# A change to a kernel

A Trainium2 kernel in raw Bass. Each change is traced through the code before it is run; then its result is given, and at the end why.

## The inputs

The reference program's inputs, by name, type and shape:

~~~text
x: float32 [16, 256, 512]
ctx_1024: float32 [16, 256, 512]
mask_Bx1x1xS2_if1: int32 [16, 1, 1, 256]
mask_BxS2_bk0: bool [16, 256]
L0_xattn_Wv: float32 [512, 512]
L0_xattn_bv: float32 [512]
L0_xattn_Wk: float32 [512, 512]
L0_xattn_bk: float32 [512]
L0_xattn_Wq: float32 [512, 512]
L0_xattn_bq: float32 [512]
L0_xattn_Wo: float32 [512, 512]
L0_xattn_bo: float32 [512]
L0_ffn_w_gate: float32 [2048, 512]
L0_ffn_w_up: float32 [2048, 512]
L0_ffn_w_down: float32 [512, 2048]
L1_xattn_ln_g: float32 [512]
L1_xattn_ln_b: float32 [512]
L1_xattn_Wq: float32 [512, 512]
L1_xattn_Wkv: float32 [512, 1024]
L1_xattn_Wo: float32 [512, 512]
L1_ffn_w_gate: float32 [8, 512]
L1_ffn_w1: float32 [8, 512, 256]
L1_ffn_w2: float32 [8, 256, 512]
L1_ffn_w3: float32 [8, 512, 256]
L1_ffn_sw1: float32 [512, 512]
L1_ffn_sw2: float32 [512, 512]
L1_ffn_sw3: float32 [512, 512]
L1_ffn_expert_bias: float32 [8]
~~~

## The kernel

This version passes the check below. Parts that the changes do not touch are left out, as marked.

~~~python
import concourse.bass as bass
from concourse import mybir
from contextlib import ExitStack
import math
F32 = mybir.dt.float32
F32R = mybir.dt.float32r
BF16 = mybir.dt.bfloat16
U32 = mybir.dt.uint32
ALU = mybir.AluOpType
ACT = mybir.ActivationFunctionType
AX = mybir.AxisListType
P = 128
BATCH, SEQ, DIM = 16, 256, 512
TOK = BATCH * SEQ
KC = DIM // P
# ... lines 16 to 18 left out
HI, LO = 0, 1
TERMS = ((HI, HI), (LO, HI), (HI, LO))
# ... lines 21 to 62 left out
class UnitOrder:
# ... lines 64 to 77 left out
    def count(self, kinds, u, el):
        def upto(n):
            return sum(v[0] in kinds for v, _ in self.order[:self.place[u, n] + 1])
# ... lines 81 to 90 left out
def attention_phase(nc, ctx, banks, tag, heads, x_in, ctx_in, mask_in, mask_value, x_out, w_views, q_bias, k_bias,
# ... lines 92 to 100 left out
    def sb(name, at, shape, dt=F32):
        return nc.alloc_sbuf_tensor_at(f"{tag}_{name}", shape, dt, offset=SB_BASE + at)
# ... lines 103 to 108 left out
    def sem(name):
        sems.append(ctx.enter_context(nc.semaphore(f"{tag}_{name}")))
        return sems[-1]
# ... lines 112 to 120 left out
    cT_odd = [placed(f"cT_odd{part}", [P, KC, SEQ], F32R) for part in (HI, LO)] if prior else None
# ... lines 122 to 140 left out
    rinv = small("rinv", [P, 4, 2 * QT])
    if prior:
        stage_q, stage_k, stage_v, stage_o = [sb(f"raw_{w}", (places[w] + 8) * KB, [P, KC * DIM])[:]
                                              for w in ("wq", "wk", "wv", "wo")]
    else:
        stage_q = probs[:, 2:4].rearrange("p s h t k -> p (s h t k)")
        stage_k = probs[:, 0:2].rearrange("p s h t k -> p (s h t k)")
        stage_v = vb[:].rearrange("p s t k -> p (s t k)")
        stage_o = pT[:].rearrange("p g h t k -> p (g h t k)")[:, 0:KC * DIM]
    bias_rows = sb("bias_rows", places["wo"] * KB, [P, KC, DIM]) if prior else None
    view_q, view_k, view_v, view_o = w_views
    MADE = ("Wq", "Wv", "Wk", "Wo") if prior else ("Wk", "Wq", "Wv", "Wo")
    WEIGHTS = {"Wv": (MADE.index("Wv"), view_v, stage_v, wv), "Wk": (MADE.index("Wk"), view_k, stage_k, wk),
               "Wq": (MADE.index("Wq"), view_q, stage_q, wq), "Wo": (MADE.index("Wo"), view_o, stage_o, wo)}
    s_bank, x_bank, pt_bank, o_bank = banks[0:4], banks[4:6], banks[6], banks[7]
    w_loaded = [sem(f"w_loaded{i}") for i in range(4)]
    (cols_loaded, ident_zero, consts_ready, w_gained, w_hi, w_lo, qbias_step, qbias_mm, cols_ready,
     x_loaded0, x_loaded1, c_loaded0, c_loaded1, m_loaded0, m_loaded1, r_loaded0, r_loaded1,
     stored0, stored1, bn_done, stats_ready, ln_step, xn_ready, mbias_ready, res_ready,
     x_done, hi_done, lo_done, v_done, s_done, ttr_done, exp_done, recip_done, even_normed, odd_normed,
     pt_done, even_out, odd_out, pv_done, othi_done, otlo_done, out_done) = [sem(s) for s in (
         "cols_loaded ident_zero consts_ready w_gained w_hi w_lo qbias_step qbias_mm cols_ready "
         "x_loaded0 x_loaded1 c_loaded0 c_loaded1 m_loaded0 m_loaded1 r_loaded0 r_loaded1 "
# ... lines 164 to 169 stand in the diff
    m_loaded, r_loaded, stored = (m_loaded0, m_loaded1), (r_loaded0, r_loaded1), (stored0, stored1)
    if QUADS == 4:
        SLOTS = [[["tc0"], ["o0a"], ["o0b"], ["tc1", "o1a", "o1b"]],
                 [["tx0", "v0a"], ["v0b"], ["tx1", "k0a"], ["k0b"]],
                 [["q0a"], ["q0b"], ["v1a"], ["v1b"]],
                 [["k1a"], ["k1b"], ["q1a"], ["q1b"]]]
    else:
        SLOTS = [[["tx0", "tx1"], ["k0a", "k0b"], ["q0a", "q0b"], ["o0a", "o0b"]],
                 [["o1a", "o1b"], ["k1a", "k1b"], ["q1a", "q1b", "v0a"], ["v0b", "v1a", "v1b"]]]
    BEHIND = ("o0", "o1")
    POOL_NORMS_EVEN = QUADS == 4
    def finished(parts):
# ... lines 182 to 188 stand in the diff
    NCOLS = sum(b is not None for b in (q_bias, k_bias, v_bias, ln_gain, ln_bias, out_bias))
    def last_batch(el):
        return isinstance(el.n, int) and el.n == batches - 1
    def quads_left(el, q):
        return (el.n - batches) * QUADS + q if isinstance(el.n, int) and el.n >= batches - 2 else None
    def bank_of(el, u):
        if u in BEHIND and last_batch(el):
            return {"o0": s_bank[0], "o1": pt_bank}[u]
        return x_bank[units.bank(u, el)]
    def owner(el, u):
        return el.plus(units.offset(u))
    def exists(el, u):
        n = el.n
        return not isinstance(n, int) or 0 <= n + units.offset(u) < batches
    def has_before(el):
        return not isinstance(el.n, int) or el.n > 0
    def next_quad(el, q):
        return (el, q + 1) if q + 1 < QUADS else (el.plus(1), 0)
    def quad_needs(q):
        return "q" + str(q // 2 if QUADS == 4 else q)
    PV_AFTER = {0: -1} if QUADS == 4 else {1: -1, 2: 0}
    def group_of(el, q, back):
        if hpg == 4:
            return (el, q - 1) if q > 0 else (el.plus(-1), GROUPS - 1)
        if back == 0:
            return el, 2 * q
        return (el, 2 * q - 1) if q > 0 else (el.plus(-1), GROUPS - 1)
    def feature_rows(u):
        bias = {"q": BQ, "k": BK}[u[0]]
        if (q_bias is None and not normed_twice) if u[0] == "q" else k_bias is None:
            bias = None
        return [2 * int(u[1]), 2 * int(u[1]) + 1], bias
    def slot_of(q, h):
        return 2 * (q % 2) + h // 2
    last = Element(0, batches - 1, batches)
    context_from = "v1" if prior else "tc1"
    gone = {"x": (xn_ready, batches * QT), "context": (x_done, units.count(ALL, context_from, last)),
            "xn": (x_done, units.count(ALL, "tx1", last)), "wv": (x_done, units.count(ALL, "v1", last)),
            "wk": (x_done, units.count(ALL, "k1", last)), "wq": (x_done, units.count(ALL, "q1", last)),
            "even q, k": (s_done, (batches - 1) * QUADS * S_SETS), "odd q, k": (s_done, batches * QUADS * S_SETS),
            "scores": (ttr_done, batches * heads * QT), "probs": (pt_done, batches * heads),
            "pT": (pv_done, batches * GROUPS), "o_bank": (otlo_done, batches * GROUPS),
            "values": (v_done, batches * QT), "work banks": (out_done, (batches - 1) * QT),
            "first scores bank": (out_done, batches * QT - 1), "all": (out_done, batches * QT)}
    made = {"rows": stored, "context": (kept_stored, batches * 32)}
    def turned_context(el, part):
        return cT_odd[part][:] if prior and el.par == 1 else cT[:, part]
    def load_weight(sp, name, half=None):
# ... lines 237 to 243 stand in the diff
            if b is not None:
                sp.dma_start(cols[:, n, :], b.rearrange("(k p) -> p k", p=P),
                             allow_slow_non_contiguous=True).then_inc(cols_loaded, 16)
        if out_bias is not None:
            sp.dma_start(bo_row[:], out_bias.rearrange("(a n) -> a n", a=1).broadcast_to([P, DIM])) \
              .then_inc(cols_loaded, 16)
    def load_first(sp, dst, src, par, done):
        sp.dma_start(dst, rows_of(src, Element(0, par, batches))).then_inc(done[par], 16)
    def load_masks(sp):
        for par in range(2):
            sp.dma_start(mraw[:, par], mask_in[par:par + 1, :].broadcast_to([P, SEQ])).then_inc(m_loaded[par], 16)
    def sync_between(sp, tile):
        if tile == 4:
            load_columns(sp)
        if 4 <= tile < 12:
            load_weight(sp, MADE[(tile - 4) // 2], (tile - 4) % 2)
        elif tile == 12:
            load_first(sp, cbuf[0][:], ctx_in, 0, c_loaded)
            sp.wait_ge(*prior.made["context"])
        elif tile == 13:
            load_masks(sp)
    def sync_beside(sp, tile):
        if tile == 29:
# ... lines 267 to 277 left out
    def sync(sp, beside=None):
        def load_kept(el):
            last_use = "k1" if isinstance(el.n, int) and el.n == 2 else "v1"
            if not isinstance(el.n, int) or el.n > 1:
                wait_apart(sp, x_done, units.count(ALL, last_use, el.plus(-2)))
            for part in (HI, LO):
                sp.dma_start(turned_context(el, part).bitcast(F32), kept[bass.ds(2 * el.n + part, 1)].rearrange("a p k n -> (a p) k n")) \
                  .then_inc(kept_loaded[el.par], 16)
        def keep(el):
            wait_apart(sp, lo_done, units.count(SPLIT, "tc1", el))
            for part in (HI, LO):
                sp.dma_start(kept[bass.ds(2 * el.n + part, 1)].rearrange("a p k n -> (a p) k n"), turned_context(el, part).bitcast(F32)) \
                  .then_inc(kept_stored, 16)
        def load(el):
            xs, cs = rows_of(x_in, el), None if prior else rows_of(ctx_in, el)
            ms = mask_in[bass.ds(el.n, 1), :].broadcast_to([P, SEQ])
            wait_apart(sp, xn_ready, (el.n - 1) * QT)
            sp.dma_start(xbuf[el.par][:], xs).then_inc(x_loaded[el.par], 16)
            if prior:
                load_kept(el)
            else:
                wait_apart(sp, x_done, units.count(ALL, "tc1", el.plus(-2)))
                sp.dma_start(cbuf[el.par][:], cs).then_inc(c_loaded[el.par], 16)
            wait_apart(sp, mbias_ready, el.n - 1)
            sp.dma_start(mraw[:, el.par], ms).then_inc(m_loaded[el.par], 16)
        def store(el):
            dst = rows_of(x_out, el)
            wait_apart(sp, out_done, (el.n + 1) * QT)
# ... lines 306 to 313 stand in the diff
            load_masks(sp)
            load_weight(sp, "Wo")
            load_first(sp, xbuf[1][:], x_in, 1, x_loaded)
            load_first(sp, cbuf[1][:], ctx_in, 1, c_loaded)
            load_first(sp, resb[:, 0], x_in, 0, r_loaded)
            keep(Element(0, 0, batches))
        else:
            for par in range(2):
                sp.wait_ge(*prior.made["all rows"][par])
            load_kept(Element(0, 1, batches))
        def iteration(el):
            if el.has(2):
                load(el.plus(2))
            if beside and last_batch(el.plus(1)):
                beside.sync_first(sp)
            nxt, prev = el.plus(1), el.plus(-1)
            if has_before(el):
                store(prev)
            if el.has(1):
                rs = rows_of(x_in, nxt)
                if has_before(el):
                    wait_apart(sp, stored[prev.par], prev.dma())
                sp.dma_start(resb[:, nxt.par], rs).then_inc(r_loaded[nxt.par], 16)
            if not prior and el.has(1):
# ... lines 338 to 357 left out
    def normalise(pool, el):
# ... lines 359 to 364 left out
        if not isinstance(el.n, int) or el.n > 0:
            wait_apart(pool, x_done, units.count(ALL, "tx1", el.plus(-1)))
# ... lines 367 to 381 left out
    def query_bias_rows(pool, step):
        if step == 0:
            pool.wait_ge(w_loaded[WEIGHTS["Wq"][0]], 16 * W_PIECES)
# ... lines 385 to 391 left out
        to, add = ((0, 1), (2, 3), (0, 2))[step - 2]
# ... lines 393 to 423 left out
            normalise(pool, Element(0, 1, batches))
        else:
            normalise(pool, Element(0, 1, batches))
            norm_probs(Element(0, 0, batches), 0, 0)
            norm_probs(Element(0, 0, batches), 0, 1)
        def iteration(el):
            for q in range(QUADS):
                ne, nq = next_quad(el, q)
                if QUADS == 4:
                    norm_probs(el, q, 1)
                if beside and quads_left(el, q):
                    beside.gpsimd_beside(pool, 2 * quads_left(el, q))
                for m in (range(2) if QUADS == 2 else range(1)) if nq > 0 or el.has(1) else ():
                    norm_probs(ne, nq, m)
                if beside and quads_left(el, q):
                    beside.gpsimd_beside(pool, 2 * quads_left(el, q) + 1)
                if q == QUADS // 2 - 1 and el.has(2):
                    normalise(pool, el.plus(2))
                if q == QUADS - 1 and out_bias is not None:
                    add_out_bias(el)
        if beside:
            beside.gpsimd_constants(pool)
        run_elements(pool, batches, iteration)
# ... lines 447 to 452 stand in the diff
        if name == "Wq" and normed_twice:
            act.wait_ge(w_gained, KC)
        nc.scalar.activation(w[:, HI].rearrange("p k n -> p (k n)"), stage, ACT.Copy).then_inc(w_hi, 1)
        if name == "Wo" and normed_twice:
            act.wait_ge(cols_ready, 1)
        if name == "Wq":
            act.wait_ge(cols_loaded, NCOLS * 16)
    def hi_of(act, el, u):
        if u[0] == "o":
            return
        act.wait_ge(x_done, units.count(ALL, u, el))
        src = bank_of(el, u)
        t = int(u[-1])
        if u[0] == "v":
            nc.scalar.activation(vb[:, el.par, t], src[:], ACT.Copy).then_inc(v_done, 1)
        elif u[0] == "t":
            dst = {"c": cT, "x": xnT}[u[1]]
            if u == "tc0":
                wait_for(act, kept_stored, el.n * 32)
            nc.scalar.activation(dst[:, HI, :, t * P:(t + 1) * P],
                                 src[:].rearrange("p (k n) -> p k n", k=KC), ACT.Copy) \
                .then_inc(hi_done, 1)
        else:
            dst = {"q": qT, "k": kT}[u[0]]
            fs, bias = feature_rows(u)
            if bias is None:
                nc.scalar.activation(dst[el.par][:, HI, fs[0]:fs[0] + 2].rearrange("p f n -> p (f n)"),
                                     src[:], ACT.Copy).then_inc(hi_done, 1)
            else:
                for m, f in enumerate(fs):
                    last = nc.scalar.activation(dst[el.par][:, HI, f], src[:, m * SEQ:(m + 1) * SEQ],
                                                ACT.Identity, bias=cols[:, bias, f:f + 1])
                last.then_inc(hi_done, 1)
    def gain_weight(act):
        n, _, stage, _ = WEIGHTS["Wq"]
        act.wait_ge(w_loaded[n], 16 * W_PIECES)
        act.wait_ge(cols_loaded, NCOLS * 16)
        act.wait_ge(qbias_step, KC)
        for k in range(KC):
            rows = stage[:, k * DIM:(k + 1) * DIM]
            nc.scalar.activation(rows, rows, ACT.Identity, scale=cols[:, GAIN, k:k + 1]).then_inc(w_gained, 1)
    def scalar_beside(act, tile):
        if tile == 9:
            gain_weight(act)
        elif 10 <= tile < 14:
            if tile == 13:
                bias_column(act)
            hi_of_weight(act, MADE[tile - 10])
    def scalar_units(act, part):
        for u in PROLOGUE[:2] if part == 0 else PROLOGUE[2:5]:
            hi_of(act, Element(0, 0, batches), u)
    def scalar(act, beside=None):
        def hi_of_slot(el, q, j):
            for u in finished(SLOTS[q][j]):
                if exists(el, u):
                    hi_of(act, owner(el, u), u)
# ... lines 509 to 518 left out
        def probs_out(el, q, j):
            h = 4 * q + j
            act.wait_ge(pt_done, el.n * heads + h + 1)
            nc.scalar.activation(pT[:, (h // hpg) % 2, h % hpg].rearrange("p t n -> p (t n)"),
                                 pt_bank[:], ACT.Copy).then_inc(odd_out, 1)
        def attn_hi(el, g):
            act.wait_ge(pv_done, el.n * GROUPS + g + 1)
            if v_bias is None:
                nc.scalar.activation(oT[el.par % OT_SETS][:, HI, g], o_bank[:, 0:SEQ], ACT.Copy).then_inc(othi_done, 1)
            else:
                nc.scalar.activation(oT[el.par % OT_SETS][:, HI, g], o_bank[:, 0:SEQ], ACT.Identity,
                                     bias=cols[:, BV, g:g + 1]).then_inc(othi_done, 1)
        def attn_hi_after(el, q, j):
            if j in PV_AFTER:
                ge, g = group_of(el, q, PV_AFTER[j])
                if ge is el or has_before(el):
                    attn_hi(ge, g)
        start = Element(0, 0, batches)
        if prior:
            hi_of(act, start, "q0")
            hi_of(act, start, "v0")
            exps(start, 0, 0)
            exps(start, 0, 1)
            hi_of(act, start, "v1")
            exps(start, 0, 2)
            exps(start, 0, 3)
            hi_of(act, start, "k1")
            hi_of(act, start, "q1")
# ... lines 547 to 559 stand in the diff
            exps(start, 0, 0)
            exps(start, 0, 1)
            hi_of(act, start, "v1")
            exps(start, 0, 2)
            exps(start, 0, 3)
            hi_of(act, start, "q1")
        def quad_of_16(el, q):
            ne, nq = next_quad(el, q)
            more = nq > 0 or el.has(1)
            if more:
                exps(ne, nq, 0)
            attn_hi_after(el, q, 0)
            hi_of_slot(el, q, 0)
            probs_out(el, q, 1)
            if more:
                exps(ne, nq, 1)
            hi_of_slot(el, q, 1)
            if more:
                exps(ne, nq, 2)
            hi_of_slot(el, q, 2)
            probs_out(el, q, 3)
            if more:
                exps(ne, nq, 3)
            hi_of_slot(el, q, 3)
# ... lines 584 to 586 left out
            if more:
                exps(ne, nq, 0)
            hi_of_slot(el, q, 0)
            probs_out(el, q, 1)
            attn_hi_after(el, q, 1)
            if more:
                exps(ne, nq, 1)
            hi_of_slot(el, q, 1)
            if more:
                exps(ne, nq, 2)
            attn_hi_after(el, q, 2)
            if more:
                exps(ne, nq, 3)
            hi_of_slot(el, q, 2)
            probs_out(el, q, 3)
            hi_of_slot(el, q, 3)
        def iteration(el):
            for q in range(QUADS):
                (quad_of_16 if QUADS == 4 else quad_of_8)(el, q)
                if beside and quads_left(el, q):
                    beside.scalar_beside(act, quads_left(el, q))
        run_elements(act, batches, iteration)
        attn_hi(Element(0, batches - 1, batches), GROUPS - 1)
    def lo_of_weight(dve, name, piece=None):
# ... lines 611 to 617 stand in the diff
        last.then_inc(w_lo, 1)
        if name == "Wq" and normed_twice:
            dve.wait_ge(cols_ready, 1)
        if name == "Wq":
            dve.wait_ge(cols_loaded, NCOLS * 16)
    def row_stats(dve, el):
        dve.wait_ge(x_loaded[el.par], el.dma())
        wait_for(dve, xn_ready, el.n * QT)
        for t in range(QT):
            nc.vector.bn_stats(stats[:, t], xbuf[el.par][:, t]).then_inc(bn_done, 1)
        wait_apart(dve, bn_done, (el.n + 1) * QT)
        for t in range(QT):
            last = nc.vector.bn_aggr(mv[:, t], stats[:, t])
        last.then_inc(stats_ready, 1)
    def mask_bias(dve, el):
        dve.wait_ge(m_loaded[el.par], el.dma())
        nc.vector.tensor_scalar(mbias[:, el.par], mraw[:, el.par], 0.0, mask_value,
                                ALU.is_equal, ALU.mult).then_inc(mbias_ready, 1)
    def rows_out(dve, el, t):
        if out_bias is None:
            dve.wait_ge(r_loaded[el.par], el.dma())
        else:
            dve.wait_ge(res_ready, (el.n + 1) * QT)
# ... lines 641 to 643 left out
    def lo_of(dve, el, u):
        if u[0] == "v":
            return
        t = int(u[-1])
        if u[0] == "o":
            rows_out(dve, el, t)
            return
        dve.wait_ge(hi_done, units.count(SPLIT, u, el))
        src = bank_of(el, u)
        if u[0] == "t":
            dst = {"c": cT, "x": xnT}[u[1]]
            cut = slice(t * P, (t + 1) * P)
            nc.vector.tensor_tensor(dst[:, LO, :, cut], src[:].rearrange("p (k n) -> p k n", k=KC),
                                    dst[:, HI, :, cut].bitcast(F32), ALU.subtract).then_inc(lo_done, 1)
            return
        dst = {"q": qT, "k": kT}[u[0]]
        fs, bias = feature_rows(u)
        if bias is None:
            hi, lo = (dst[el.par][:, part, fs[0]:fs[0] + 2].rearrange("p f n -> p (f n)")
                      for part in (HI, LO))
            nc.vector.tensor_tensor(lo, src[:], hi.bitcast(F32), ALU.subtract).then_inc(lo_done, 1)
        else:
            for m, f in enumerate(fs):
                last = nc.vector.scalar_tensor_tensor(
                    dst[el.par][:, LO, f], src[:, m * SEQ:(m + 1) * SEQ], cols[:, bias, f:f + 1],
                    dst[el.par][:, HI, f].bitcast(F32), ALU.add, ALU.subtract)
            last.then_inc(lo_done, 1)
    def vector_beside(dve, tile):
        if 12 <= tile < 28:
            lo_of_weight(dve, MADE[(tile - 12) // KC], (tile - 12) % KC)
        elif tile == 29:
            row_stats(dve, Element(0, 0, batches))
        elif tile == 30:
            mask_bias(dve, Element(0, 0, batches))
    def vector_units(dve):
        for u in PROLOGUE[:5]:
            lo_of(dve, Element(0, 0, batches), u)
    def vector(dve, beside=None):
# ... lines 682 to 705 left out
        def lo_of_slot(el, q, j):
            for u in finished(SLOTS[q][j]):
                if exists(el, u):
                    lo_of(dve, owner(el, u), u)
            if beside and QUADS == 2 and quads_left(el, q):
                beside.vector_slot(dve, quads_left(el, q), j)
        def attn_lo(el, g):
            dve.wait_ge(othi_done, el.n * GROUPS + g + 1)
            if v_bias is None:
                nc.vector.tensor_tensor(oT[el.par % OT_SETS][:, LO, g], o_bank[:, 0:SEQ], oT[el.par % OT_SETS][:, HI, g].bitcast(F32),
                                        ALU.subtract).then_inc(otlo_done, 1)
            else:
                nc.vector.scalar_tensor_tensor(oT[el.par % OT_SETS][:, LO, g], o_bank[:, 0:SEQ], cols[:, BV, g:g + 1],
                                               oT[el.par % OT_SETS][:, HI, g].bitcast(F32), ALU.add, ALU.subtract) \
                    .then_inc(otlo_done, 1)
        def attn_lo_after(el, q, j):
            if j in PV_AFTER:
                ge, g = group_of(el, q, PV_AFTER[j])
                if ge is el or has_before(el):
                    attn_lo(ge, g)
        start = Element(0, 0, batches)
        if prior:
            lo_of(dve, start, "q0")
            row_stats(dve, Element(0, 1, batches))
            for h in range(4):
                scores_out(start, 0, h)
            recip(start, 0, 0)
            lo_of(dve, start, "k1")
# ... lines 734 to 748 stand in the diff
            lo_of_weight(dve, "Wo")
            dve.wait_ge(mbias_ready, 1)
            for h in range(4):
                scores_out(start, 0, h)
            recip(start, 0, 0)
            row_stats(dve, Element(0, 1, batches))
            lo_of(dve, start, "q1")
        def lows_of_slot_behind(el, q, j):
            pe_el, pq = (el, q - 1) if q > 0 else (el.plus(-1), QUADS - 1)
            if q > 0 or has_before(el):
                for u in finished(SLOTS[pq][j]):
                    if exists(pe_el, u) and not (j == 2 and u[0] == "o"):
                        lo_of(dve, owner(pe_el, u), u)
        def quad_of_16(el, q):
            ne, nq = next_quad(el, q)
            more = nq > 0 or el.has(1)
            probs_out(el, q, 0)
            if beside and quads_left(el, q):
                beside.vector_scales(dve, quads_left(el, q))
            recip(el, q, 1)
            lows_of_slot_behind(el, q, 2)
            if q == 1:
                lows_of_slot_behind(el, q, 3)
# ... lines 772 to 787 left out
            for u in finished(SLOTS[q][2]):
                if u[0] == "o" and exists(el, u):
                    lo_of(dve, owner(el, u), u)
# ... lines 791 to 794 left out
            if q == 1 and el.has(2):
                row_stats(dve, el.plus(2))
        def quad_of_8(el, q):
# ... lines 798 to 823 left out
            if q == 0 and el.has(2):
                row_stats(dve, el.plus(2))
# ... lines 826 to 833 left out
        last = Element(0, batches - 1, batches)
# ... lines 835 to 847 left out
    def bank_free(pe, el, u):
# ... lines 849 to 856 left out
        if v is None:
            if prior:
                pe.wait_ge(*prior.gone["gate bank" if u == "tc0" else "up bank"])
# ... lines 860 to 871 left out
    def use(pe, el, u):
        part, u = (u[-1], u[:-1]) if u[-1] in "ab" else ("", u)
        halves = {"a": range(KC // 2), "b": range(KC // 2, KC), "": range(KC)}[part]
        if part != "b":
# ... lines 876 to 898 left out
        else:
            w = wq if u[0] == "q" else wk
            if u[0] == "q":
                pe.wait_ge(lo_done, units.count(SPLIT, "tx1", el))
            else:
                context_ready(pe, el, "tc1")
            for m, f in enumerate(feature_rows(u)[0]):
                if part == "ab"[1 - m]:
# ... lines 907 to 914 left out
        if part != "a":
# ... lines 916 to 919 left out
    def tensor_units(pe):
        pe.wait_ge(consts_ready, 2)
        for u in PROLOGUE[:5]:
            if u == "k0":
                pe.wait_ge(w_lo, 4)
            use(pe, Element(0, 0, batches), u)
    def tensor(pe, beside=None):
# ... lines 927 to 931 left out
        def scores(el, q):
            pe.wait_ge(lo_done, units.count(SPLIT, quad_needs(q), el))
            wait_for(pe, ttr_done, (el.n * QUADS + q) * 4 * QT)
            def products(t, hs):
                for a, b in TERMS:
                    for h in hs:
                        f = (4 * q + h) // hpg
                        r = slice((h % hpg) * hd, (h % hpg + 1) * hd)
# ... lines 940 to 957 left out
        def probs_v(el, g):
# ... lines 959 to 962 left out
            for kt in range(QT):
                for m in range(hpg):
                    c = slice(m * hd, (m + 1) * hd)
# ... lines 966 to 969 left out
        if prior:
            for u in PROLOGUE[5:7]:
# ... lines 972 to 974 left out
            for u in PROLOGUE[7:]:
                use(pe, Element(0, 0, batches), u)
        else:
            pe.wait_ge(consts_ready, 2)
            needs = {"k0": "Wk", "q0": "Wq", "v0": "Wv"}
            for u in PROLOGUE[:8]:
                if u in needs:
                    pe.wait_ge(w_lo, WEIGHTS[needs[u]][0] + 1)
                use(pe, Element(0, 0, batches), u)
            scores(Element(0, 0, batches), 0)
            for u in PROLOGUE[8:]:
                use(pe, Element(0, 0, batches), u)
            pe.wait_ge(w_lo, WEIGHTS["Wo"][0] + 1)
# ... lines 988 to 1009 left out
        last = Element(0, batches - 1, batches)
# ... lines 1011 to 1023 left out
def ternary_ffn_phase(nc, ctx, banks, tag, x_in, x_out, w_gate, w_up, w_down, prior, tiles=TOK // P):
# ... lines 1025 to 1030 left out
    SLICES = 4
    PIECES = 16
    SN = WN // SLICES
    def sb(name, at, shape, dt=F32):
        return nc.alloc_sbuf_tensor_at(f"{tag}_{name}", shape, dt, offset=SB_BASE + at)
    sems = []
    def sem(name):
        sems.append(ctx.enter_context(nc.semaphore(f"{tag}_{name}")))
        return sems[-1]
# ... lines 1040 to 1044 left out
    raw = [[sb(f"raw{n}_{c}", at * KB, [P, SN]) for c, at in enumerate(places)]
           for n, places in enumerate(((0, 8, 32, 40), (16, 24, 48, 56), (100, 108, 132, 140)))]
    tern = [[sb(f"tern{n}_{c}", at * KB, [P, SN], BF16) for c, at in enumerate(places)]
# ... lines 1048 to 1062 left out
    part = sb("part", smalls[0], [P, 3, DIM])
# ... lines 1064 to 1081 left out
    (s_loaded, w_abs, w_part, w_total, w_scale, w_rounded, w_integer, w_turned, w_out,
     consts_ready, ident_zero) = [sem(n) for n in (
         "s_loaded w_abs w_part w_total w_scale w_rounded w_integer w_turned w_out "
         "consts_ready ident_zero").split()]
    down_turned = [sem(f"down_turned{half}") for half in range(2)]
    w_loaded = [[sem(f"w_loaded{i}_{c}") for c in range(SLICES)] for i in range(3)]
    turns = []
    for n, dst in enumerate((wg, wu)):
        for half in range(IK // 8):
# ... lines 1091 to 1099 left out
    (const_ready, x_loaded0, x_loaded1, r_loaded0, r_loaded1, stored0, stored1, bn_done, stats_ready, ln_step,
     xn_ready, xmax_ready, xmax_step, xs_ready, x_round, xq_ready, tx_out0, tx_out1, th_out00, th_out01, th_out10, th_out11,
     g_done, silu_done, u_done,
     h_done, hmax_step, hpart_ready, hs_ready, hmax_ready, h_round, hq_ready, d_done, out_done) = [sem(n) for n in (
# ... lines 1104 to 1120 left out
    def load_slice(sp, n, c):
        view = (w_gate, w_up, w_down)[n].rearrange("(t p) c -> p t c", p=P)
        cut = view[:, :, c * DIM:(c + 1) * DIM] if n == 2 else view[:, 4 * c:4 * c + 4]
        sp.dma_start(raw[n][c][:].rearrange("p (t c) -> p t c", c=DIM), cut).then_inc(w_loaded[n][c], 16)
# ... lines 1125 to 1138 left out
    def sync_sums(sp, el):
        for i in pieces_of(el):
            wait_apart(sp, w_abs, i)
            for n, w in enumerate((w_gate, w_up, w_down.rearrange("r (h c) -> (r h) c", c=DIM))):
                sp.dma_start(part[:, n], w[bass.ts(i, P), :]).then_inc(s_loaded, 16)
# ... lines 1144 to 1179 left out
    def half_of_tile(half):
        return slice(half * HK * P, (half + 1) * HK * P)
    def number(el):
        return el.n if isinstance(el.n, int) else None
    def sync(sp, beside=None):
# ... lines 1185 to 1234 left out
    def rounded(pool, n, c):
        pool.wait_ge(w_scale, 3)
        wait_apart(pool, w_loaded[n][c], 16)
# ... lines 1238 to 1275 left out
    def gpsimd(pool, beside=None):
        def round_h(el):
            wait_apart(pool, hmax_step, el.n * 2 + 2)
            for half in range(HALVES):
                cut = half_of_tile(half)
                if not isinstance(el.n, int) or el.n > 1:
                    wait_apart(pool, hq_ready, (el.n - 2) * HALVES + half + 1)
                nc.gpsimd.tensor_scalar(hround[:, el.par, cut], hid[:, el.par, cut], hmax[:, el.par, 2:3], MAGIC,
# ... lines 1284 to 1299 left out
    def integer(act, n, c):
        act.wait_ge(w_rounded, n * SLICES + c + 1)
        wait_for(act, w_integer, PLACE_FREE[n * SLICES + c])
        if n < 2:
            nc.scalar.activation(tern[n][c][:], raw[n][c][:], ACT.Copy, bias=-MAGIC).then_inc(w_integer, 1)
# ... lines 1305 to 1320 left out
    def scalar(act, beside=None):
# ... lines 1322 to 1339 left out
        def integers_h(el, half):
# ... lines 1341 to 1343 left out
            cut = half_of_tile(half)
            nc.scalar.activation(hq[:, el.par, cut], hround[:, el.par, cut], ACT.Copy, bias=-MAGIC).then_inc(hq_ready, 1)
# ... lines 1346 to 1359 left out
    def vector_sums(dve, el, quad):
        pieces = pieces_of(el)
        for i in pieces[:1] if quad == 2 else pieces[1:] if quad == 3 else []:
            dve.wait_ge(s_loaded, i * 48 + 48)
            nc.vector.tensor_reduce(wsum[:, :, bass.ds(i, 1)], part[:], AX.X, ALU.add, apply_absolute_value=True) \
# ... lines 1365 to 1380 left out
    def row_stats(dve, el):
        dve.wait_ge(x_loaded[el.par], el.dma())
        wait_for(dve, ln_step, (el.n - 1) * 4)
        nc.vector.bn_stats(stats[:, el.par], xbuf[:, el.par]).then_inc(bn_done, 1)
        wait_apart(dve, bn_done, el.n + 1)
        nc.vector.bn_aggr(mv[:, el.par], stats[:, el.par]).then_inc(stats_ready, 1)
# ... lines 1387 to 1397 left out
    def vector_beside(dve, quad):
        if quad == -4:
            row_stats(dve, first[0])
            row_stats(dve, first[1])
# ... lines 1402 to 1415 left out
    def vector(dve, beside=None):
# ... lines 1417 to 1448 left out
        row_stats(dve, first[2])
        hidden(first[0], steady=False)
        row_stats(dve, first[3])
        def iteration(el):
# ... lines 1453 to 1457 left out
            if el.has(4):
                row_stats(dve, el.plus(4))
# ... lines 1460 to 1462 left out
    def turn(pe, numbers):
        for i in numbers:
            n, _, src = turns[i]
            pe.wait_ge(w_integer, n * SLICES + max(c for c, _ in src) + 1)
# ... lines 1467 to 1535 left out
def routed_ffn_phase(nc, ctx, banks, tag, x_in, out, w_gate, w1, w2, w3, sw1, sw2, sw3, expert_bias, prior, spent, cleared,
# ... lines 1537 to 1546 left out
    def sb(name, at, shape, dt=F32):
        return nc.alloc_sbuf_tensor_at(f"{tag}_{name}", shape, dt, offset=SB_BASE + at)
    sems = []
    def sem(name):
        sems.append(ctx.enter_context(nc.semaphore(f"{tag}_{name}")))
        return sems[-1]
# ... lines 1553 to 1560 left out
    raw = [[sb(f"raw{n}_{half}", at * KB, [P, 2, DIM]) for half, at in enumerate(places)]
# ... lines 1562 to 1566 left out
    ew13 = [[sb(f"{n}_{h}", at * KB, [P, EH, KC, HID]) for h, at in enumerate((0, 164))] for n in ("ew1", "ew3")]
# ... lines 1568 to 1606 left out
    lower_e, before = [small(n, [P, EXPERTS, EXPERTS]) for n in ("lower_e", "before")]
# ... lines 1608 to 1615 left out
    w_loaded = [sem(f"sw_loaded{n}") for n in range(3)]
    (x_loaded, r_loaded0, r_loaded1, stored0, stored1, gate_loaded, bias_loaded, e_loaded, ident_zero, zeros_ready,
     ident_ready, consts_step, consts_ready, fold_ready, gate_turned, gate_split, w_turned, w_hi, w_lo, bn_done,
# ... lines 1619 to 1622 left out
     first_stored) = [sem(n) for n in (
         "x_loaded r_loaded0 r_loaded1 stored0 stored1 gate_loaded bias_loaded e_loaded ident_zero zeros_ready "
         "ident_ready consts_step consts_ready fold_ready gate_turned gate_split w_turned w_hi w_lo bn_done "
# ... lines 1626 to 1632 left out
    last = Element(LAST // 2, LAST % 2, groups)
# ... lines 1634 to 1653 left out
        for i, (u, f, half) in enumerate(halves):
# ... lines 1655 to 1661 left out
    def load_raw(sp, n, w):
        view = w.rearrange("(t p) c -> p t c", p=P)
        for half in range(2):
            sp.dma_start(raw[n][half][:], view[:, 2 * half:2 * half + 2]).then_inc(w_loaded[n], 16)
# ... lines 1666 to 1725 left out
        run_elements(sp, groups, iteration, ahead=4)
# ... lines 1727 to 1767 left out
    def gpsimd(pool):
        def lo_h(g, f):
            wait_apart(pool, h_hi, g.n * KC + f + 1)
            nc.gpsimd.tensor_tensor(hidT[g.par][:, LO, f], hid[:, f % 2], hidT[g.par][:, HI, f].bitcast(F32),
                                    ALU.subtract).then_inc(h_lo, 1)
# ... lines 1773 to 1816 left out
    def hi_x(act, g, t):
        act.wait_ge(tx_done, g.n * TILES + t + 1)
        nc.scalar.activation(xnT[g.par][:, HI, :, t * P:(t + 1) * P],
                             t_bank[t][:].rearrange("p (k n) -> p k n", k=KC), ACT.Copy).then_inc(tx_hi, 1)
    def scalar_slot(act, quad, j):
        for i in TURNED.get((quad, j), ()):
# ... lines 1823 to 1826 left out
            nc.scalar.activation(sw[n][:, HI, k], turn_bank(i)[:], ACT.Copy).then_inc(w_hi, 1)
# ... lines 1828 to 1831 left out
    def scalar(act):
# ... lines 1833 to 1836 left out
        def hi_h(g, f):
# ... lines 1838 to 1840 left out
            nc.scalar.activation(hidT[g.par][:, HI, f], hid[:, f % 2], ACT.Copy).then_inc(h_hi, 1)
        def logits_out(g):
            act.wait_ge(lT_done, g.n + 1)
            wait_for(act, lg_done, g.n)
            nc.scalar.activation(logitsT[:], l_bank[0:64, :], ACT.Copy).then_inc(lT_out, 1)
# ... lines 1846 to 1848 left out
        def turned_onehot(i):
            wait_for(act, ab_done, 4 * (i - 1))
            act.wait_ge(ohT_done, i + 1)
            nc.scalar.activation(onehotT[:, i % 2], ohT_bank[:], ACT.Copy).then_inc(ohT_out, 1)
# ... lines 1853 to 1859 left out
        def iteration(g):
            if number(g) == LAST:
                for u, i, half in last_order():
# ... lines 1863 to 1871 left out
                    elif u == "end" and i == 0:
                        act.wait_ge(hsumT_done, 1)
                        act.wait_ge(zeros_again, 1)
                        for half in range(2):
                            nc.scalar.activation(
                                hsumT[:, :, 4 * half:4 * half + 4, 0:EXPERTS],
                                l_bank[:, 0:HK * P].rearrange("p (k c b n) -> p k c b n", k=HK, c=4, b=2)
                                [:, :, :, 0, half * EXPERTS:(half + 1) * EXPERTS], ACT.Copy).then_inc(hsumT_ready, 1)
                    elif u == "end" and i == 1:
                        act.wait_ge(fourths_done, 1)
                        nc.scalar.activation(fourths[:], ab_bank[0][:], ACT.Copy).then_inc(fourths_out, 1)
# ... lines 1883 to 1896 left out
            if number(g) == 0:
                act.wait_ge(table_done, 1)
                nc.scalar.activation(table[:], l_bank[:, 0:HID], ACT.Copy).then_inc(table_hi, 1)
        run_elements(act, groups, iteration)
    def row_stats(dve, g):
        dve.wait_ge(x_loaded, g.n * 16 + 16)
        wait_for(dve, ln_step, g.n * 4)
        for t in range(TILES):
            last_of = nc.vector.bn_stats(stats[:, t], xbuf[:, t])
        last_of.then_inc(bn_done, 1)
        wait_apart(dve, bn_done, g.n + 1)
        for t in range(TILES):
            last_of = nc.vector.bn_aggr(mv[:, t], stats[:, t])
        last_of.then_inc(stats_ready, 1)
    def lo_x(dve, g, t):
        dve.wait_ge(tx_hi, g.n * TILES + t + 1)
        part = xnT[g.par][:, :, :, t * P:(t + 1) * P]
        nc.vector.tensor_tensor(part[:, LO], t_bank[t][:].rearrange("p (k n) -> p k n", k=KC), part[:, HI].bitcast(F32),
                        ALU.subtract).then_inc(tx_lo, 1)
    def vector_slot(dve, quad, j):
        for i in TURNED.get((quad, j), ()):
            n, k = turns[i]
            dve.wait_ge(w_hi, i + 1)
            nc.vector.tensor_tensor(sw[n][:, LO, k], turn_bank(i)[:], sw[n][:, HI, k].bitcast(F32), ALU.subtract) \
                .then_inc(w_lo, 1)
        if (quad, j) == (-1, 1):
# ... lines 1923 to 1925 left out
            nc.vector.tensor_copy(gateT[:, :, HI, 0:EXPERTS], gate_in).then_inc(gate_split, 1)
            dve.wait_ge(gate_split, 1)
            nc.vector.tensor_tensor(gateT[:, :, LO, 0:EXPERTS], gate_in, gateT[:, :, HI, 0:EXPERTS].bitcast(F32),
                                    ALU.subtract).then_inc(gate_split, 1)
# ... lines 1930 to 1934 left out
    def vector_beside(dve, quad):
        if quad == -2:
            dve.wait_ge(cleared, 1)
            row_stats(dve, first[0])
# ... lines 1939 to 1946 left out
    def vector(dve):
# ... lines 1948 to 1977 left out
        def route(g):
# ... lines 1979 to 1985 left out
            V.tensor_tensor(expo[:], lg[:], over_experts(top[:]), ALU.subtract).then_inc(shifted, 1)
# ... lines 1987 to 2035 left out
        def rows_lo(i):
            for j in range(4):
                dve.wait_ge(hrow_hi, 4 * i + j + 1)
                V.scalar_tensor_tensor(hrow[:, i % 2, j, HID:2 * HID], act_a[:, i % 2, j],
                                       weight[:, 2 * i + j // 2, j % 2:j % 2 + 1], hrow[:, i % 2, j, 0:HID].bitcast(F32),
                                       ALU.mult, ALU.subtract).then_inc(hrow_lo, 1)
# ... lines 2042 to 2052 left out
        row_stats(dve, first[1])
        def iteration(g):
# ... lines 2055 to 2072 left out
            for f in range(KC):
# ... lines 2074 to 2076 left out
                if f == 0 and g.has(2):
                    row_stats(dve, g.plus(2))
# ... lines 2079 to 2111 left out
    def tensor_ahead(pe, quad, j):
        if (quad, j) in ((-2, 3), (-1, 0)):
            pe.wait_ge(w_lo, SHARED - 1 if quad == -2 else SHARED)
    def tensor_beside(pe, quad, j):
        for i in TURNED.get((quad, j), ()):
# ... lines 2117 to 2123 left out
            if k == 0:
                pe.wait_ge(w_loaded[n], 32)
            if 2 <= i < SHARED:
                pe.wait_ge(w_lo, i - 1)
            elif i >= SHARED + 3:
                pe.wait_ge(w_lo, i - 2)
# ... lines 2130 to 2140 left out
        if (quad, j) in ROWS_TURNED:
            pe.wait_ge(w_lo, len(turns))
# ... lines 2143 to 2145 left out
    def tensor(pe):
        def logits_turned(g):
            pe.wait_ge(tx_lo, g.n * TILES + TILES)
            wait_for(pe, table_out, 0 if number(g) in (0, 1) else 1 if number(g) == 2 else 2)
            for k in range(KC):
                nc.tensor.matmul(l_bank[0:64, :], gateT[:, k].rearrange("p b e -> p (b e)"), xnT[g.par][:, HI, k],
                                 start=(k == 0), stop=False, skip_group_check=True)
            for k in range(KC):
                ins = nc.tensor.matmul(l_bank[0:32, :], gateT[:, k, HI], xnT[g.par][:, LO, k], start=False,
# ... lines 2155 to 2187 left out
        def expert_rows(n):
# ... lines 2189 to 2193 left out
            for h in range(2):
                window = slice(EXPERTS - h * EXPERTS, 5 * EXPERTS - h * EXPERTS)
# ... lines 2196 to 2296 left out
def decoder_kernel(nc, x, ctx_1024, mask_if, mask_bk, a_wv, a_bv, a_wk, a_bk, a_wq, a_bq, a_wo, a_bo, f_gate, f_up, f_down,
# ... lines 2298 to 2311 left out
    with ExitStack() as ctx:
# ... lines 2313 to 2323 left out
        with nc.Block() as block:
            @block.sync
            def _(sp):
# ... lines 2327 to 2331 left out
            def _(pool):
# ... lines 2333 to 2337 left out
            def _(act):
# ... lines 2339 to 2343 left out
            def _(dve):
# ... lines 2345 to 2349 left out
            def _(pe):
# ... lines 2351 to 2372 left out
~~~

## The check

Each version is built for the chip and then run in the instruction-level simulator with its race detector on. The run must end, and the outputs must be finite and agree with the reference within bounds. A version can fail by a data race, a semaphore race, a deadlock, NaN or inf, wrong values, a read of memory that it has not written, or a refusal by the build. The simulator fills memory that was never written with NaN and refuses most reads of bytes that still belong to an earlier tile.

## Change 1, to the kernel above

~~~diff
--- before.py
+++ after.py
@@ -164,6 +164,7 @@
          "stored0 stored1 bn_done stats_ready ln_step xn_ready mbias_ready res_ready "
          "x_done hi_done lo_done v_done s_done ttr_done exp_done recip_done even_normed odd_normed "
          "pt_done even_out odd_out pv_done othi_done otlo_done out_done").split()]
+    second_half_loaded = None if prior else sem("second_half_loaded")
     kept_stored = None if prior else sem("kept_stored")
     kept_loaded = [sem(f"kept_loaded{i}") for i in range(2)] if prior else None
     x_loaded, c_loaded = (x_loaded0, x_loaded1), (c_loaded0, c_loaded1)
@@ -182,7 +183,7 @@
         return [u.rstrip("b") for u in parts if u[-1] != "a"]
     UNITS = [u for quad in SLOTS for parts in quad for u in finished(parts)]
     ALL, SPLIT = "tvkqo", "tkq"
-    PROLOGUE = ["tc0", "tc1", "tx0", "tx1", "k0", "k1", "q0", "v0", "v1", "q1"]
+    PROLOGUE = ["tc0", "tc1", "k0", "k1", "tx0", "tx1", "q0", "v0", "v1", "q1"]
     if prior:
         PROLOGUE = ["tc0", "tc1", "tx0", "tx1", "k0", "q0", "v0", "v1", "k1", "q1"]
     units = UnitOrder(PROLOGUE, UNITS, BEHIND, batches)
@@ -237,7 +238,8 @@
         n, view, stage, _ = WEIGHTS[name]
         cut = range(KC) if half is None else range(half * KC // 2, (half + 1) * KC // 2)
         sp.dma_start(stage.rearrange("p (k n) -> p k n", k=KC)[:, cut.start:cut.stop],
-                     view.rearrange("(k p) n -> p k n", p=P)[:, cut.start:cut.stop]).then_inc(w_loaded[n], 16)
+                     view.rearrange("(k p) n -> p k n", p=P)[:, cut.start:cut.stop]) \
+          .then_inc(second_half_loaded if half == 1 and not prior else w_loaded[n], 16)
     W_PIECES = 2 if prior else 1
     def load_columns(sp):
         for n, b in enumerate((q_bias, k_bias, v_bias, ln_gain, ln_bias)):
@@ -306,8 +308,9 @@
             sp.dma_start(dst, resb[:, el.par]).then_inc(stored[el.par], 16)
         if not prior:
             load_first(sp, cbuf[0][:], ctx_in, 0, c_loaded)
+            load_weight(sp, "Wk", 0)
+            load_weight(sp, "Wk", 1)
             load_first(sp, xbuf[0][:], x_in, 0, x_loaded)
-            load_weight(sp, "Wk")
             load_weight(sp, "Wq")
             load_columns(sp)
             load_weight(sp, "Wv")
@@ -447,6 +450,19 @@
     def bias_column(act):
         act.wait_ge(qbias_mm, 1)
         nc.scalar.activation(cols[:, BQ], s_bank[0][:, 0:KC], ACT.Copy, scale=-2.0).then_inc(cols_ready, 1)
+    def hi_of_half(act, name, half):
+        n, _, stage, w = WEIGHTS[name]
+        cut = slice(half * KC * DIM // 2, (half + 1) * KC * DIM // 2)
+        act.wait_ge((w_loaded[n], second_half_loaded)[half], 16)
+        nc.scalar.activation(w[:, HI].rearrange("p k n -> p (k n)")[:, cut], stage[:, cut], ACT.Copy).then_inc(w_hi, 1)
+    def lo_of_half(dve, name, half):
+        n, _, stage, w = WEIGHTS[name]
+        cut = slice(half * KC * DIM // 2, (half + 1) * KC * DIM // 2)
+        hi, lo = (w[:, part].rearrange("p k n -> p (k n)")[:, cut] for part in (HI, LO))
+        dve.wait_ge(w_hi, half + 1)
+        last = nc.vector.tensor_tensor(lo, stage[:, cut], hi.bitcast(F32), ALU.subtract)
+        if half == 1:
+            last.then_inc(w_lo, 1)
     def hi_of_weight(act, name):
         n, _, stage, w = WEIGHTS[name]
         act.wait_ge(w_loaded[n], 16 * W_PIECES)
@@ -547,13 +563,14 @@
         else:
             hi_of(act, start, "tc0")
             hi_of(act, start, "tc1")
-            hi_of_weight(act, "Wk")
+            hi_of_half(act, "Wk", 0)
+            hi_of_half(act, "Wk", 1)
+            hi_of_weight(act, "Wq")
+            hi_of(act, start, "k0")
+            hi_of(act, start, "k1")
             hi_of(act, start, "tx0")
             hi_of(act, start, "tx1")
-            hi_of_weight(act, "Wq")
-            hi_of(act, start, "k0")
             hi_of_weight(act, "Wv")
-            hi_of(act, start, "k1")
             hi_of(act, start, "q0")
             hi_of_weight(act, "Wo")
             hi_of(act, start, "v0")
@@ -611,7 +628,7 @@
         n, _, stage, w = WEIGHTS[name]
         hi, lo = (w[:, part].rearrange("p k n -> p (k n)") for part in (HI, LO))
         cut = slice(0, KC * DIM) if piece is None else slice(piece * DIM, (piece + 1) * DIM)
-        dve.wait_ge(w_hi, n + 1)
+        dve.wait_ge(w_hi, n + 1 if prior else n + 2)
         last = nc.vector.tensor_tensor(lo[:, cut], stage[:, cut], hi[:, cut].bitcast(F32), ALU.subtract)
         if piece is not None and piece < KC - 1:
             return
@@ -734,15 +751,16 @@
             recip(start, 0, 1)
             lo_of(dve, start, "q1")
         else:
-            row_stats(dve, start)
             lo_of(dve, start, "tc0")
             lo_of(dve, start, "tc1")
-            lo_of_weight(dve, "Wk")
-            lo_of(dve, start, "tx0")
-            lo_of(dve, start, "tx1")
+            lo_of_half(dve, "Wk", 0)
+            lo_of_half(dve, "Wk", 1)
+            row_stats(dve, start)
             lo_of_weight(dve, "Wq")
             lo_of(dve, start, "k0")
             lo_of(dve, start, "k1")
+            lo_of(dve, start, "tx0")
+            lo_of(dve, start, "tx1")
             lo_of_weight(dve, "Wv")
             lo_of(dve, start, "q0")
             mask_bias(dve, start)
~~~

### Trace

**Step 1. The hunks in order.**
- A new semaphore `second_half_loaded` exists only when `prior` is None.
- The first-phase `PROLOGUE` moves k0, k1 ahead of tx0, tx1.
- `load_weight` sends half 1 of a first-phase load to the new semaphore.
- The sync queue loads Wk in two halves, before xbuf[0].
- `hi_of_half` and `lo_of_half` are new. They touch stage_k, wk, w_hi and w_lo.
- The ACT prologue becomes tc0, tc1, Wk halves, Wq, k0, k1, tx0, tx1, Wv, q0, Wo, v0.
- `lo_of_weight` waits w_hi at n + 2 in the first phase.
- The DVE prologue is tc0, tc1, Wk halves, row_stats, Wq, k0, k1, tx0, tx1, Wv, q0.

**Step 2. Load semaphores.** Does any wait mix two DMAs? In the first phase `load_weight(sp, "Wk", 0)` adds 16 to w_loaded[0], and `load_weight(sp, "Wk", 1)` adds 16 to `second_half_loaded`. `hi_of_half` waits `(w_loaded[n], second_half_loaded)[half], 16`. The Trainium skill's DMA page warns that two DMAs in flight on one semaphore can fill each other's count, and that only the full 16 means landed. Here each half has a semaphore of its own and waits for the full 16. Wq, Wv and Wo pass half None, giving 16 each on w_loaded[1], [2], [3] with `W_PIECES` 1. With `prior` set, `half == 1 and not prior` is false, so both halves still go to w_loaded[n] and the wait stays at 32.

**Step 3. Shapes of the halves.** The DMA cut is k 0:2 or 2:4 of KC = 4. On the flat 2048 columns that is 0:1024 and 1024:2048. The compute cut is `half * KC * DIM // 2`, giving 0 to 1024 and then 1024 to 2048. The ranges agree. ACT copies SBUF to SBUF; DVE subtracts two SBUF inputs over all partitions, both starting at partition 0. The different-quadrant hazard does not arise, and the operands have the form that `lo_of_weight` uses for a piece.

**Step 4. w_hi and w_lo counts.** ACT increments w_hi: Wk half 0 gives 1, half 1 gives 2, Wq 3, Wv 4, Wo 5. `lo_of_half` waits 1 and then 2. `lo_of_weight` waits n + 2: Wq (n = 1) 3, Wv 4, Wo 5. These match. With `prior`, n + 1 is unchanged.

w_lo rises once for Wk, on half 1, then to 2, 3, 4. PE waits `WEIGHTS[...][0] + 1`: Wk 1, Wq 2, Wv 3, Wo 4.

Is LO half 0 covered, since its instruction carries no increment? The PSUM page states that the VectorE queue is strict FIFO, and the VectorE page says the next op does not start until the pipe empties, while warning that this does not make a same-engine read-after-write safe without a semaphore. DVE does not read LO here; PE does, behind the semaphore fired by the later op's completion. Half 0 precedes half 1 on that queue, so w_lo = 1 follows both writes.

**Step 5. Do engine orders agree with PROLOGUE?** `UnitOrder.count` counts positions in the order.

x_done: tc0 1, tc1 2, k0 3, k1 4, tx0 5, tx1 6, q0 7, v0 8. PE issues `PROLOGUE[:8]`, the same list. ACT's `hi_of` calls come as tc0, tc1, k0, k1, tx0, tx1, q0, v0, so hi_done runs 1 to 7 in order over the split units. DVE's `lo_of` calls are the same without v. Therefore a wait on hi_done 3 means k0, as `units.count(SPLIT, "k0")` gives.

The last two units, v1 and q1, did not move.

**Step 6. PSUM banks.** Does the swap put two live units in one x_bank? If banks alternate by position, k0 moves from place 4 to 2 and tx0 from 2 to 4, so parity is kept. The rule of `units.bank` and the body of `bank_free` are left out. Both are called with u and el, and `bank_of` on ACT and DVE uses the same `units.bank` as its source. Nothing printed fixes a bank by hand for these units.

**Step 7. Deadlock by hand.** PE: tc0, tc1, then k0 waits w_lo 1. ACT: tc0, tc1, Wk halves take w_hi to 2. DVE: lo tc0, lo tc1, halves take w_lo to 1. k0 can start.

DVE then does row_stats, waiting x_loaded[0], which the sync queue issues without any wait. ACT does Wq and waits cols_loaded, also issued without a wait. DVE lo of Wq needs w_hi 3, already coming. ACT hi k0 needs x_done 3; DVE lo k0 needs hi_done 3; k1 likewise.

tx0 on PE needs the normalised rows, which follow stats_ready, already given. ACT tx0, tx1; DVE lo tx0, tx1 reach lo_done 6, so q0's wait on tx1 is met. ACT Wv gives w_hi 4, DVE w_lo 3, and PE v0 proceeds. ACT Wo follows q0 and gives 5, before DVE's lo of Wo. No cycle.

One new edge remains: row_stats now lies behind lo tc0, tc1, which need PE's `consts_ready` 2. If Pool made the constants only after normalising element 0, this would close a cycle. Lines 393 to 423, where Pool opens, are left out, so this cannot be settled; the printed prologue starts with `normalise(pool, Element(0, 1, batches))` as a later item.

**Step 8. Bias and column reads.** k0 with a k bias reads cols on ACT and DVE. ACT's `cols_loaded` wait sits in `hi_of_weight("Wq")`, DVE's in `lo_of_weight("Wq")`. Both still precede k0 on their queues, which is why Wq stays ahead of k0.

**Step 9. Staging reuse.** stage_k is probs slots 0 and 1, stage_q slots 2 and 3, stage_v is vb. Probabilities come only after scores, which wait lo_done of a q unit, later on DVE than the Wk and Wq subtracts. vb is written by v0 after PE waited w_lo 3, after DVE read stage_v. Closed.

**Step 10. Other users of the counts.** `keep(Element(0, 0, batches))` waits lo_done at tc1 = 2, unmoved. `load` waits x_done for tc1 of two elements before, also unmoved at element 0. `normalise` for element 1 waits x_done at tx1 of element 0, now 6 instead of 4, with PE reaching 6 before anything that needs element 1. In loop iterations the affine form is in left-out lines, but it reads the same order list.

**Step 11. Semaphore budget.** The core has 256. The first phase names 42 plus 4 plus 1, now 48, equal to what the prior phase takes. The total over all phases cannot be formed from the printed lines.

**Step 12. Weighing.** The riskiest new access is PE's read of wk LO's first half, whose writer carries no increment. It closes on `last.then_inc(w_lo, 1)` after half 1 on an in-order queue, behind `pe.wait_ge(w_lo, WEIGHTS[needs[u]][0] + 1)`. The residual doubts are the hidden Pool opening (deadlock) and the semaphore total (refusal). Everything printed agrees, so a pass is the forecast.

Verdict before the run: it passes the check (chance of passing: 86 in 100).

### Result

The version passed the check. It also gave the right result on a Trainium2 chip.

## Why change 1 passed

A near version failed with a semaphore race:

~~~text
SemaphoreRace: Activation (I-4221) waits for semaphore $101 a_w_loaded0 >= 16, which can be met by SP (I-264) (incremented it to 16) and also by SP (I-265) (incremented it to 32): on hardware the wait may pass after either.
~~~

From that version to this one:

~~~diff
--- before.py
+++ after.py
@@ -165,4 +165,5 @@
          "x_done hi_done lo_done v_done s_done ttr_done exp_done recip_done even_normed odd_normed "
          "pt_done even_out odd_out pv_done othi_done otlo_done out_done").split()]
+    second_half_loaded = None if prior else sem("second_half_loaded")
     kept_stored = None if prior else sem("kept_stored")
     kept_loaded = [sem(f"kept_loaded{i}") for i in range(2)] if prior else None
@@ -238,5 +239,6 @@
         cut = range(KC) if half is None else range(half * KC // 2, (half + 1) * KC // 2)
         sp.dma_start(stage.rearrange("p (k n) -> p k n", k=KC)[:, cut.start:cut.stop],
-                     view.rearrange("(k p) n -> p k n", p=P)[:, cut.start:cut.stop]).then_inc(w_loaded[n], 16)
+                     view.rearrange("(k p) n -> p k n", p=P)[:, cut.start:cut.stop]) \
+          .then_inc(second_half_loaded if half == 1 and not prior else w_loaded[n], 16)
     W_PIECES = 2 if prior else 1
     def load_columns(sp):
@@ -452,5 +454,5 @@
         n, _, stage, w = WEIGHTS[name]
         cut = slice(half * KC * DIM // 2, (half + 1) * KC * DIM // 2)
-        act.wait_ge(w_loaded[n], 16 * (half + 1))
+        act.wait_ge((w_loaded[n], second_half_loaded)[half], 16)
         nc.scalar.activation(w[:, HI].rearrange("p k n -> p (k n)")[:, cut], stage[:, cut], ACT.Copy).then_inc(w_hi, 1)
     def lo_of_half(dve, name, half):
~~~

The weak point is the split load of Wk. The DMA page says several engines finish a DMA independently, each adding to its semaphore, so with two DMAs in flight on one semaphore a count of 16 need not mean that the first landed.

The near version sent both halves to `w_loaded[n]` and waited `16 * (half + 1)`. SP I-264 and I-265 took `a_w_loaded0` to 16 and 32, and the message says the Activation wait for 16 could pass after either. On a chip the ACT copy of columns 0 to 1023 could then read stage bytes that have not arrived; that harm was not run.

The passing version sends half 1 to `second_half_loaded` and waits `(w_loaded[n], second_half_loaded)[half], 16`. Each first-phase weight-load semaphore then has one DMA, and 16 is its full count. The rule is the skill page's and the message's.

The second phase still puts both halves on `w_loaded[n]`, but waits `16 * W_PIECES` = 32, the total of both, so no partial count is used. In the first phase the kernel before the change loaded Wk in one DMA and waited for 16.

The reordered prologue also holds: PE, ACT and DVE all take tc0, tc1, k0, k1, tx0, tx1, q0, so the counts from `PROLOGUE` match.

The trace in hindsight. The forecast was right. Step 2 decided it: one semaphore per half, waited at the full 16, which is what the near version lacked. Recounted: w_hi 1 to 5 against waits 1, 2, 3, 4, 5; w_lo 1 to 4; tx1 at x_done 6, formerly 4; 42 + 4 + 1 + 1 = 48 first-phase semaphores. Step 6 rested on the left-out `units.bank` and `bank_free`, step 7 on Pool's left-out opening, step 11 on an unformed total. The pass settles the deadlock doubt and the semaphore total, and the race detector reported no race over the banks; the chip run gave right values. Step 12 called the uncounted LO half the riskiest access, while the near version broke at the load wait that step 2 had closed.

To carry over. When one DMA is split in two so that work can begin on the first part, check that every increment of its semaphore that the early wait does not count is ordered after the wait or after the increments it counts; where the two parts' increments have no such order, a shared semaphore serves only a wait for the total.
